# Splitting each batch's routed-row scatter on the GPSIMD queue into two halves issued at different times

A Trainium2 kernel in raw Bass, reviewed for correctness before it was run.

## The reference

~~~python
import numpy as np
import jax
import jax.numpy as jnp
def _softmax(x, axis=-1):
    return jax.nn.softmax(x, axis=axis)
def _gelu(x):
    return jax.nn.gelu(x, approximate=True)
def _silu(x):
    return jax.nn.silu(x)
def _sigmoid(x):
    return jax.nn.sigmoid(x)
def _layernorm(x, axis=-1, eps=1e-05):
    m = jnp.mean(x, axis=axis, keepdims=True)
    v = jnp.var(x, axis=axis, keepdims=True)
    return (x - m) / jnp.sqrt(v + eps)
def _scatter_add(tgt, idx, src, axis=0):
    return tgt.at[idx].add(src)
def _segment_sum(src, seg, n):
    return jax.ops.segment_sum(src, seg, n)
kernel_name = 'mk_prb_d1_jaxref_r8_336b27'
def setup_inputs(seed: int=0):
    np.random.seed(seed)
    _w = jnp.asarray
    def _L0_attn_setup():
        import jax, jax.numpy as jnp
        import numpy as np
        EPS = 1e-06
        def _rmsnorm(x, scale):
            var = jnp.mean(jnp.square(x), axis=-1, keepdims=True)
            return x * jax.lax.rsqrt(var + EPS) * scale
        key = jax.random.key(seed)
        ks = jax.random.split(key, 6)
        B, S, D, H, Dh = (2, 256, 128, 16, 64)
        x = jax.random.normal(ks[0], (B, S, D), dtype=jnp.float32)
        norm_scale = jnp.ones((D,), dtype=jnp.float32)
        wq = jax.random.normal(ks[1], (D, H, Dh), dtype=jnp.float32) / np.sqrt(D)
        wk = jax.random.normal(ks[2], (D, H, Dh), dtype=jnp.float32) / np.sqrt(D)
        wv = jax.random.normal(ks[3], (D, H, Dh), dtype=jnp.float32) / np.sqrt(D)
        w_out = jax.random.normal(ks[4], (H, Dh, D), dtype=jnp.float32) / np.sqrt(H * Dh)
        b_out = jnp.zeros((D,), dtype=jnp.float32)
        return {'x': x, 'norm_scale': norm_scale, 'wq': wq, 'wk': wk, 'wv': wv, 'w_out': w_out, 'b_out': b_out}
    _L0_attn_in = _L0_attn_setup()
    def _L0_ffn_setup():
        import jax, jax.numpy as jnp
        import numpy as np
        EMB, HID, E, TOPK = (128, 512, 8, 2)
        key = jax.random.key(seed)
        ks = jax.random.split(key, 10)
        s = 0.02
        return {'x': jax.random.normal(ks[0], (4, 256, EMB), jnp.float32), 'rw1': s * jax.random.normal(ks[1], (EMB, HID), jnp.float32), 'rb1': jnp.zeros((HID,), jnp.float32), 'rw2': s * jax.random.normal(ks[2], (HID, E), jnp.float32), 'rb2': jnp.zeros((E,), jnp.float32), 'w1': s * jax.random.normal(ks[3], (E, EMB, HID), jnp.float32), 'b1': jnp.zeros((E, HID), jnp.float32), 'w2': s * jax.random.normal(ks[4], (E, HID, EMB), jnp.float32), 'b2': jnp.zeros((E, EMB), jnp.float32)}
    _L0_ffn_in = _L0_ffn_setup()
    _d = {'L0_attn_x': _L0_attn_in['x'], 'L0_attn_norm_scale': _L0_attn_in['norm_scale'], 'L0_attn_wq': _L0_attn_in['wq'], 'L0_attn_wk': _L0_attn_in['wk'], 'L0_attn_wv': _L0_attn_in['wv'], 'L0_attn_w_out': _L0_attn_in['w_out'], 'L0_attn_b_out': _L0_attn_in['b_out'], 'L0_ffn_rw1': _L0_ffn_in['rw1'], 'L0_ffn_rb1': _L0_ffn_in['rb1'], 'L0_ffn_rw2': _L0_ffn_in['rw2'], 'L0_ffn_rb2': _L0_ffn_in['rb2'], 'L0_ffn_w1': _L0_ffn_in['w1'], 'L0_ffn_b1': _L0_ffn_in['b1'], 'L0_ffn_w2': _L0_ffn_in['w2'], 'L0_ffn_b2': _L0_ffn_in['b2']}
    _x0 = _d['L0_attn_x']
    _d['L0_attn_x'] = jax.random.normal(jax.random.fold_in(jax.random.key(seed), 1), (16, 512, 128), dtype=_x0.dtype)
    del _x0
    return _d
def reference(L0_attn_x, L0_attn_norm_scale, L0_attn_wq, L0_attn_wk, L0_attn_wv, L0_attn_w_out, L0_attn_b_out, L0_ffn_rw1, L0_ffn_rb1, L0_ffn_rw2, L0_ffn_rb2, L0_ffn_w1, L0_ffn_b1, L0_ffn_w2, L0_ffn_b2):
    def _L0_attn_ref(x, norm_scale, wq, wk, wv, w_out, b_out):
        import jax, jax.numpy as jnp
        import numpy as np
        EPS = 1e-06
        def _rmsnorm(x, scale):
            var = jnp.mean(jnp.square(x), axis=-1, keepdims=True)
            return x * jax.lax.rsqrt(var + EPS) * scale
        dtype = x.dtype
        softmax_dtype = jnp.float32
        h = _rmsnorm(x, norm_scale)
        q = jnp.einsum('bsd,dhe->bshe', h, wq)
        k = jnp.einsum('bsd,dhe->bshe', h, wk)
        v = jnp.einsum('bsd,dhe->bshe', h, wv)
        head_dim = q.shape[-1]
        scale = head_dim ** (-0.5)
        q = (q * scale).astype(softmax_dtype)
        kf = k.astype(softmax_dtype)
        weights = jnp.einsum('bqhd,bkhd->bhqk', q, kf)
        weights = jax.nn.softmax(weights, axis=-1).astype(dtype)
        new_vals = jnp.einsum('bhqk,bkhd->bqhd', weights, v).astype(dtype)
        out = jnp.einsum('bqhe,hed->bqd', new_vals, w_out) + b_out
        return out
    def _L0_ffn_ref(x, rw1, rb1, rw2, rb2, w1, b1, w2, b2):
        import jax, jax.numpy as jnp
        import numpy as np
        EMB, HID, E, TOPK = (128, 512, 8, 2)
        B, S, D = x.shape
        logits = jax.nn.silu(jnp.einsum('bsd,dh->bsh', x, rw1) + rb1)
        logits = jnp.einsum('bsh,he->bse', logits, rw2) + rb2
        k_logits, k_index = jax.lax.top_k(logits, TOPK)
        k_prob = jax.nn.softmax(k_logits, axis=-1)
        xf = x.reshape(B * S, D)
        k_index_f = k_index.reshape(B * S, TOPK)
        k_prob_f = k_prob.reshape(B * S, TOPK)
        out = jnp.zeros_like(xf)
        for e in range(E):
            we = jnp.sum(jnp.where(k_index_f == e, k_prob_f, 0.0), axis=-1)
            h = jax.nn.silu(xf @ w1[e] + b1[e]) @ w2[e] + b2[e]
            out = out + we[:, None] * h
        return out.reshape(B, S, D)
    x = L0_attn_x
    xn = _layernorm(x, axis=-1)
    x = x + _L0_attn_ref(xn, L0_attn_norm_scale, L0_attn_wq, L0_attn_wk, L0_attn_wv, L0_attn_w_out, L0_attn_b_out) + _L0_ffn_ref(xn, L0_ffn_rw1, L0_ffn_rb1, L0_ffn_rw2, L0_ffn_rb2, L0_ffn_w1, L0_ffn_b1, L0_ffn_w2, L0_ffn_b2)
    return x
_drawn_inputs = setup_inputs
def setup_inputs(seed=0):
    import zlib
    import numpy as np
    out = dict(_drawn_inputs(seed))
    spreads = {'L0_attn_norm_scale': (1.0, 0.2),
     'L0_attn_b_out': (0.0, 0.1),
     'L0_ffn_rb1': (0.0, 0.277),
     'L0_ffn_rb2': (0.0, 0.1),
     'L0_ffn_b1': (0.0, 0.46),
     'L0_ffn_b2': (0.0, 0.1)}
    factors = {}
    for name, (base, spread) in spreads.items():
        noise = np.random.default_rng([zlib.crc32(name.encode()), seed]).standard_normal(out[name].shape)
        drawn = base * np.exp(spread * noise) if base else spread * noise
        out[name] = jnp.asarray(drawn.astype(out[name].dtype))
    for name, factor in factors.items():
        out[name] = (out[name] * factor).astype(out[name].dtype)
    return out
~~~

## The kernel before

This version passed the check below.

Parts that the change does not touch are left out, as marked.

~~~python
import itertools
from contextlib import ExitStack
import numpy as np
import concourse.bass as bass
from concourse import mybir
F32 = mybir.dt.float32
F32R = mybir.dt.float32r
I32 = mybir.dt.int32
U32 = mybir.dt.uint32
ALU = mybir.AluOpType
ACT = mybir.ActivationFunctionType
AX = mybir.AxisListType
P = 128
D = 128
S = 512
H = 16
DH = 64
HP = H // 2
QT = S // P
E = 8
HID = 512
NC = HID // P
GB = 2 * HP
GH = 4
STEPS = 8
RING = 12
PRB = 3
BIG = 1.0e30
ROW = 132
WARM = 12
WSPLIT = 24
LOADS = "id wk0 wk1 wq0 wq1 wv0 wv1 ns r10 rb1 r2 rb2 consts tri wo bo tiles bias".split()
SEMS = (["load_" + name for name in LOADS] + """
# ... lines 34 to 62 left out
def block_kernel(nc, x, wq, wk, wv, wout, ns, bout, rw1, rb1, rw2, rb2, w1, w2, bias, brows, ident, tri, consts, out):
    T = x.shape[0]
    NB = T // S
    UNITS = 4 * NB
    TIMES = 4 * UNITS
    REGION = T + S
    NT = (2 * T) // S + E - 1
    EARLY = NB // 2
    FIRST = EARLY * GB + 11
    LAST = NB - 1
    with ExitStack() as ctx:
        def sb(name, shape, dt=F32, to=ctx):
            return to.enter_context(nc.sbuf_tensor(name, shape, dt))
        xin = sb("xin", [P, 3, QT, D])
        idn = sb("idn", [P, P])
        TRI = sb("TRI", [P, P])
        ONES = sb("ONES", [P, P])
        CON = sb("CON", [P, 3, QT * E])
        TILES = sb("TILES", [P, NT])
        WQ = sb("WQ", [P, H * DH])
        WK = sb("WK", [P, 2, H * DH], F32R)
        WV = sb("WV", [P, H * DH])
        WO = sb("WO", [P, HP, D])
# ... lines 86 to 88 left out
        NS = sb("NS", [P, 1])
        BO = sb("BO", [P, 1])
        HALF = sb("HALF", [P, 2 * QT])
# ... lines 92 to 95 left out
        HR = sb("HR", [P, QT, D])
        TOK = sb("TOK", [P, NB * QT], I32)
        HF = sb("HF", [P, S])
        HFS = sb("HFS", [P, 2, S], F32R)
        V4 = sb("V4", [P, 2, S // 32, 2 * DH])
        QS = sb("QS", [P, 2, GH, S // 2])
        KS = sb("KS", [P, 2, GH, S])
        PR = sb("PR", [P, PRB, 2, S])
        PT = sb("PT", [P, 2, S // 32, 32 * RING])
        NM = sb("NM", [P, 4, 2])
        junk = sb("junk", [1, 4])
        RS = sb("RS", [P, 2, 2, STEPS])
        RI = sb("RI", [P, 2, 32])
        RT = sb("RT", [P, 2, 32])
        RB = sb("RB", [P, GH, S // 2])
        OT = sb("OT", [P, GH, S // 2])
        acc = sb("acc", [P, QT, D])
        LG = sb("LG", [P, QT, E])
        gt = sb("gt", [P, 8, QT, E])
        gm = sb("gm", [P, 8, QT])
        PM = sb("PM", [P, 2, QT + 1, E])
        IDX = sb("IDX", [P, 3, 2, QT], U32)
        BIN = sb("BIN", [P, E, 16])
        BT = sb("BT", [P, 3, 16])
        IDW = sb("IDW", [P, 4, QT, 2])
# ... lines 121 to 124 left out
        REG = sb("REG", [1, 2 * NT + E], I32)
        PAD = sb("PAD", [P, QT, ROW])
        with ExitStack() as routing:
            XQ = sb("XQ", [P, 2, QT, D], F32, routing)
            XR = sb("XR", [P, 3, 2, QT, ROW], F32, routing)
            XT = sb("XT", [P, S], F32, routing)
            R1 = sb("R1", [P, HID], F32, routing)
            R2 = sb("R2", [P, NC, 32], F32, routing)
            HS = sb("HS", [P, NC, S], F32, routing)
            TH = sb("TH", [P, 2, S], F32, routing)
            LG4 = sb("LG4", [P, S], F32, routing)
            RAW = sb("RAW", [P, 2, 512], F32, routing)
            SPL = sb("SPL", [P, 2, 2, 512], F32R, routing)
        E1 = sb("E1", [P, 2, 2, 512], F32R)
        E2 = sb("E2", [P, 2, 512])
        XG = sb("XG", [P, 2, QT, ROW])
        X2 = sb("X2", [P, 2, 2, S], F32R)
        HH = sb("HH", [P, 2, NC, S])
        ZT = sb("ZT", [P, 2, S])
        B2 = sb("B2", [P, 3, D])
        YS = sb("YS", [P, 2, QT, D])
        l_rows = nc.dram_tensor("l_rows", (2, GH, 2 * STEPS, 32), F32, kind="Internal").ap()
        slots = nc.dram_tensor("slots", (E * REGION + (E - 1) * S, ROW), F32, kind="Internal").ap()
        w_tab = nc.dram_tensor("w_tab", (E, P, 2 * 512), F32, kind="Internal").ap()
        b_tab = nc.dram_tensor("b_tab", (E, P, 16), F32, kind="Internal").ap()
        pairs = [ctx.enter_context(nc.psum_tensor(f"pair{i}", [P, 2, 512], F32)) for i in range(4)]
        bank = [pairs[i // 2][:, i % 2, :] for i in range(8)]
        ring = Ring()
        sem = {name: ctx.enter_context(nc.semaphore("s_" + name)) for name in SEMS}
# ... lines 154 to 164 left out
        SLOTS = sorted([FIRST + 12 * k for k in range(NT - (UNITS - FIRST // 4 - 1))] + [4 * u + 2 for u in range(FIRST // 4 + 1, UNITS)])
        PLAN = {G: [] for G in range(TIMES + 8)}
        LATE = {G: [] for G in range(TIMES + 8)}
# ... lines 168 to 180 left out
        ADDED = {}
        ADDS = []
# ... lines 183 to 191 left out
        BEFORE = {name: ADDED[ADDS[k - 1][0]] if k else 0 for k, (name, _) in enumerate(ADDS)}
# ... lines 193 to 454 left out
        BANK = ring.of
# ... lines 456 to 804 left out
                step = STEPS * g + s
                act.wait_ge(sem["dve_max"], step + 1)
                if step >= PRB:
                    act.wait_ge(sem["dve_tr"], step - PRB + 1)
                elif step == PRB - 1:
                    act.wait_ge(sem["pe_warm"], WARM)
                if g >= 2:
                    act.wait_ge(sem["dve_ri"], g - 1)
                at = place_of(g, s)[1]
                for r in range(2):
                    act.do.activation(PR[:, step % PRB, r, :], bank[2 * (s % 2) + r], ACT.Exp, bias=NM[:, step % 4, r:r + 1],
                                      accum_out=RS[:, g % 2, r, at:at + 1]).then_inc(sem["act_exp"])
            def values(g, t):
                act.wait_ge(sem["pe_V"], 4 * g + t + 1)
                if g >= 2:
                    act.wait_ge(sem["pe_PV"], 2 * (g - 1))
                act.do.copy(V4[:, g % 2, 4 * t:4 * t + 4, :].rearrange("p k e -> p (k e)"), bank[BANK["V", g, t]]).then_inc(sem["act_V"])
            def logits(r):
                act.wait_ge(sem["pe_lg"], r + 1)
                act.wait_ge(sem["load_rb2"], 16)
                act.wait_ge(sem["pe_lgT"], r)
                act.do.activation(LG4[:], bank[BANK["lg", r]], ACT.Identity, bias=RB2[:], scale=0.5).then_inc(sem["act_lgs"])
            def attending(G):
                b, h = divmod(G, GB)
                u, k = divmod(G, 4)
                g, first = u // 2 + 1, u % 2 * 2
                if k == 3 and g < 2 * NB:
                    if G >= 8 * NB and not alone(G):
                        keys(g, first)
                    if not alone(G):
                        keys(g, first + 1)
                    values(g, first)
                    values(g, first + 1)
                if G < 2:
                    values(0, 2 * G)
                    values(0, 2 * G + 1)
            def router(r, c):
                ps = bank[BANK["r1", r, c]]
                act.wait_ge(sem["pe_r1"], NC * r + c + 1)
                act.wait_ge(sem["dve_rb1h"], 1)
                if c >= 2 or r:
                    act.wait_ge(sem["pool_hs"], NC * r + c - 1)
                act.do.activation(TH[:, c % 2, :], ps, ACT.Tanh, bias=RB1H[:, c:c + 1], scale=0.5).then_inc(sem["act_th"])
                act.wait_ge(sem["load_rb1"], 16)
                act.wait_ge(sem["pe_lg"], r)
                act.wait_ge(sem["pool_wlo"], 2)
                act.do.activation(HS[:, c, :], ps, ACT.Identity, bias=RB1[:, c:c + 1]).then_inc(sem["act_hz"])
            def second(r):
                act.wait_ge(sem["dve_gate"], 15 * r + 14)
                act.do.activation(gm[:, 5], gm[:, 4], ACT.Tanh, scale=0.5).then_inc(sem["act_tanh"])
            def route(G):
                r, h = divmod(G, 8)
                if r >= NB:
                    return
                if h in (2, 3):
                    router(r, 2 * h - 4)
                    router(r, 2 * h - 3)
                if h == 6:
                    logits(r)
                if r + 1 < NB and h == 7:
                    turn_x(r + 1)
            def split_raw(n):
                act.wait_ge(*side("raw", n))
                if n >= 2:
                    act.wait_ge(*side("tab", n - 2))
                act.do.copy(SPL[:, n % 2, 0], RAW[:, n % 2]).then_inc(sem["act_shi"])
            def splitting(G):
                n, ph = divmod(G - WSPLIT, 2)
                if ph == 0 and 0 <= n - 1 < E:
                    split_raw(n - 1)
            def rows_high(i):
                act.wait_ge(sem["pe_xg"], i + 1)
                act.wait_ge(sem["pe_h1"], NC * (i - 1))
                act.do.copy(X2[:, i % 2, 0], bank[BANK["xg", i]]).then_inc(sem["act_xh"])
            def biases(i):
                return sem[f"bt_{i % 3}"], 32 * (i // 3 + 1)
            def expert_in(i, c):
                n = i * NC + c
                ps = bank[BANK["h1", i, c]]
                act.wait_ge(sem["pe_h1"], n + 1)
                act.wait_ge(*biases(i))
                if n >= 2:
                    act.wait_ge(sem["dve_s"], n - 1)
                act.do.activation(ZT[:, n % 2], ps, ACT.Tanh, bias=BT[:, i % 3, 8 + c:9 + c], scale=0.5).then_inc(sem["act_zt"])
                act.wait_ge(sem["pe_w2"], i - 1)
                act.do.activation(HH[:, i % 2, c], ps, ACT.Identity, bias=BT[:, i % 3, c:c + 1]).then_inc(sem["act_zz"])
            def experts(G):
                for i, what, *c in PLAN[G]:
                    if what == "turn":
                        rows_high(i)
                    if what == "h":
                        expert_in(i, c[0])
            act.wait_ge(sem["dve_junk"], 1)
            act.do.activation(junk[:, 1:2], junk[:, 0:1], ACT.Exp)
            for c in range(2):
                weight_high(c)
            split_h(0)
            queries(0, 0)
            queries(0, 1)
            for c in range(GH):
                keys(0, c)
            for G in range(TIMES + 8):
                u, k = divmod(G, 4)
                if G == 1:
                    turn_x(0)
                if u < UNITS:
                    probs(u, 2 * k)
                    if k == 2 and u + 1 < UNITS:
                        queries(u + 1, 0)
                        queries(u + 1, 1)
                    if k == 3 and (G < 8 * NB or alone(G)) and u // 2 + 1 < 2 * NB:
                        keys(u // 2 + 1, u % 2 * 2)
                    if alone(G) and u // 2 + 1 < 2 * NB:
                        keys(u // 2 + 1, u % 2 * 2 + 1)
                    probs(u, 2 * k + 1)
                if G % GB == 10 and G // GB + 1 < NB:
                    split_h(G // GB + 1)
                if G % 8 == 3 and 0 < G // 8 <= NB:
                    second(G // 8 - 1)
                attending(G)
                splitting(G)
                route(G)
                experts(G)
        @block.gpsimd
        def _(eng):
            pool = Engine(eng)
            def power(r):
                pool.wait_ge(sem["dve_var"], 2 * r + 2)
                pool.wait_ge(sem["pool_half"], 1)
                pool.do.tensor_tensor(sqo[:, r], sqi[:], HALF[:], ALU.pow).then_inc(sem["pool_pow"])
            def weight_low(c):
                pool.wait_ge(sem["act_whi"], c + 1)
                pool.wait_ge(sem[f"load_wk{c}"], 16)
                pool.do.tensor_tensor(WK[:, 1, c * 512:(c + 1) * 512], HS[:, c], WK[:, 0, c * 512:(c + 1) * 512],
                                      ALU.subtract).then_inc(sem["pool_wlo"])
            def split_h(b):
                pool.wait_ge(sem["act_hh"], b + 1)
                pool.wait_ge(sem["pe_k"], 8 * b)
                pool.wait_ge(sem["dve_hf"], b + 1)
                pool.do.tensor_tensor(HFS[:, 1], HF[:], HFS[:, 0], ALU.subtract).then_inc(sem["pool_hl"])
            def attention_rows(b):
                mean = mv[:, b, :, 0:1].to_broadcast(full)
                rr = sqo[:, b, QT:2 * QT].unsqueeze(2).to_broadcast(full)
                pool.wait_ge(sem["dve_mv"], QT * b + QT)
                pool.wait_ge(*x_in(b))
                pool.wait_ge(sem["pe_hT"], b)
                pool.do.tensor_tensor(HR[:], xin[:, b % 3], mean, ALU.subtract).then_inc(sem["pool_hc"])
                pool.wait_ge(sem["pool_hc"], b)
                pool.wait_ge(sem["pool_pow"], b + 1)
                pool.do.tensor_tensor(HR[:], HR[:], rr, ALU.mult).then_inc(sem["pool_hr"])
            def routed_rows(r):
                mean = mv[:, r, :, 0:1].to_broadcast(full)
                rx = sqo[:, r, 0:QT].unsqueeze(2).to_broadcast(full)
                a, c = (XR[:, r % 3, k, :, 0:D] for k in range(2))
                pool.wait_ge(sem["dve_mv"], QT * r + QT)
                pool.wait_ge(*side("xq", r))
                if r >= 3:
                    pool.wait_ge(sem[f"sc_{r % 3}"], 128 * (r // 3))
                    pool.wait_ge(sem["pe_xT"], r - 2)
                pool.do.tensor_tensor(c, XQ[:, r % 2], mean, ALU.subtract).then_inc(sem["pool_xc"])
                pool.wait_ge(sem["pool_xc"], r + 1)
                pool.wait_ge(sem["pool_pow"], r + 1)
                pool.do.tensor_tensor(a, c, rx, ALU.mult).then_inc(sem["pool_xr"])
                pool.wait_ge(sem["pool_xr"], 2 * r + 1)
                pool.do.tensor_tensor(c, c, rx, ALU.mult).then_inc(sem["pool_xr"])
                pool.wait_ge(sem["pool_spare"], 1)
                for k in range(2):
                    pool.do.iota(XR[:, r % 3, k, :, D:D + 1].bitcast(I32), [[P, QT], [0, 1]], base=r * S,
                                 channel_multiplier=1).then_inc(sem["pool_tok"])
            def finish(b):
                if EARLY <= b < LAST:
                    for t in range(QT):
                        pool.wait_ge(sem["dve_sum"], b + 1)
                        pool.wait_ge(sem["pool_TOK"], 1)
                        added_before(("st", b))
                        pool.do.indirect_dma_start(
                            out, bass.IndirectOffsetOnAxis(ap=TOK[:, b * QT + t:b * QT + t + 1].bitcast(U32), axis=0),
                            xin[:, b % 3, t, :], None, compute_op=ALU.add).then_inc(sem["sadd"], 16)
            def added_before(name):
                if BEFORE[name]:
                    pool.wait_ge(sem["sadd"], BEFORE[name])
                else:
                    for b in range(EARLY - 3, EARLY):
                        pool.wait_ge(sem[f"st_{b % 3}"], 16 * (b // 3 + 1))
                    pool.wait_ge(sem["base"], 16)
                    pool.wait_ge(sem["spare_out"], 16)
            def attending(G):
                b, h = divmod(G, GB)
                if h == 7 and b:
                    finish(b - 1)
                if h == (1 if b else 7) and b + 1 < NB:
                    attention_rows(b + 1)
                if h == 10 and b + 1 < NB:
                    split_h(b + 1)
            def router(r, c):
                pool.wait_ge(sem["act_th"], NC * r + c + 1)
                pool.wait_ge(sem["act_hz"], NC * r + c + 1)
                pool.do.tensor_tensor(TH[:, c % 2, :], TH[:, c % 2, :], HS[:, c, :], ALU.mult).then_inc(sem["pool_tz"])
                pool.wait_ge(sem["pool_tz"], NC * r + c + 1)
                pool.do.tensor_tensor(HS[:, c, :], HS[:, c, :], TH[:, c % 2, :], ALU.add).then_inc(sem["pool_hs"])
            def scatter(r, behind):
                for k, t in itertools.product(range(2), range(QT)):
                    pool.wait_ge(sem["dve_gate"], 15 * r + 15)
                    pool.wait_ge(sem["pool_tok"], 2 * r + 2)
                    pool.wait_ge(sem["pool_xr"], 2 * r + 2)
                    if behind:
                        pool.wait_ge(sem["pe_PV"], behind)
                    pool.do.indirect_dma_start(
                        slots, bass.IndirectOffsetOnAxis(ap=IDX[:, r % 3, k, t:t + 1], axis=0), XR[:, r % 3, k, t, :],
                        None).then_inc(sem[f"sc_{r % 3}"], 16)
            def route(G):
                r, h = divmod(G, 8)
                if r == NB and h == 4:
                    scatter(r - 1, 0)
                if r >= NB:
                    return
                if h in (2, 3):
                    router(r, 2 * h - 4)
                    router(r, 2 * h - 3)
                if r + 1 < NB:
                    if h == 5:
                        power(r + 1)
                        routed_rows(r + 1)
                if r and h == 6:
                    scatter(r - 1, 2 * r + 1)
            def splitting(G):
                n, ph = divmod(G - WSPLIT, 2)
                if ph == 0 and 0 <= n - 1 < E:
                    n -= 1
                    pool.wait_ge(sem["act_shi"], n + 1)
                    if n >= 2:
                        pool.wait_ge(*side("tab", n - 2))
                    pool.do.tensor_tensor(SPL[:, n % 2, 1], RAW[:, n % 2], SPL[:, n % 2, 0],
                                          ALU.subtract).then_inc(sem["pool_slo"])
            def notes(i):
                pool.wait_ge(*side("rows", i))
                if i >= 4:
                    pool.wait_ge(sem["sadd"], ADDED["sadd", i - 4])
                pool.do.tensor_copy(IDW[:, i % 4], XG[:, i % 2, :, D:D + 2]).then_inc(sem["pool_idw"])
            def add_rows(i, start):
                pool.wait_ge(sem["dve_ys"], i + 1)
                added_before(("sadd", i))
                if start:
                    pool.wait_ge(sem["dve_max"], start)
                for t in range(QT):
                    pool.do.indirect_dma_start(
                        out, bass.IndirectOffsetOnAxis(ap=IDW[:, i % 4, t, 0:1].bitcast(U32), axis=0), YS[:, i % 2, t, :], None,
                        compute_op=ALU.add).then_inc(sem["sadd"], 16)
            def experts(G):
                if G % 4 == 2 and G > 2:
                    for i, what, *c in PLAN[G - 3]:
                        if what == "back":
                            add_rows(i, 2 * G + 1)
                for i, what, *c in PLAN[G]:
                    if what == "turn":
                        notes(i)
                    if what == "back" and G % 4 != 3:
                        add_rows(i, 0)
            pool.do.memset(HALF[:], -0.5).then_inc(sem["pool_half"])
            power(0)
            pool.do.memset(XR[:].rearrange("p a k t d -> p (a k t) d")[:, :, D:ROW], 0.0).then_inc(sem["pool_spare"])
            pool.wait_ge(sem["dve_hc"], QT)
            weight_low(0)
            split_h(0)
            weight_low(1)
            routed_rows(0)
            pool.do.memset(PAD[:], 0.0).then_inc(sem["pool_pad0"])
            pool.wait_ge(sem["pool_pad0"], 1)
            pool.do.iota(PAD[:, :, D:D + 1].bitcast(I32), [[P, QT], [0, 1]], base=T, channel_multiplier=1).then_inc(sem["pool_pad"])
            pool.do.iota(TOK[:], [[P, NB * QT]], base=0, channel_multiplier=1).then_inc(sem["pool_TOK"])
            for G in range(TIMES + 8):
                attending(G)
                if G == 10:
                    pool.wait_ge(sem["load_bias"], 16)
                    pool.do.tensor_scalar(BIN[:, :, 8:16], BIN[:, :, 0:8], 0.5, None, ALU.mult).then_inc(sem["pool_bhalf"])
                splitting(G)
                experts(G)
                route(G)
        @block.sync
        def _(eng):
            sp = Engine(eng)
            def load(name, dst, src):
                sp.do.dma_start(dst, src).then_inc(sem["load_" + name], 16)
            def load_x(b):
                if b < NB:
                    if b >= 3:
                        if b - 3 < EARLY:
                            sp.wait_ge(sem[f"st_{b % 3}"], 16 * (b // 3))
                        else:
                            sp.wait_ge(sem["sadd"], ADDED["st", b - 3])
                    sp.do.dma_start(xin[:, b % 3], xv[b]).then_inc(sem[f"x_{b % 3}"], 16)
            def load_q(r):
                if r < NB:
                    if r >= 2:
                        sp.wait_ge(sem["pool_xc"], r - 1)
                        sp.wait_ge(sem["dve_bn"], QT * (r - 2) + QT)
                    sp.do.dma_start(XQ[:, r % 2], xv[r]).then_inc(sem[f"xq_{r % 2}"], 16)
            def spread(u):
                done = sem[f"rrow_{u % 2}"]
                sp.wait_ge(sem["dve_rt"], u + 1)
                if u >= 2:
                    sp.wait_ge(*side("RB", u - 2, 32))
                for c in range(4):
                    sp.do.dma_start(l_rows[u % 2][c], RT[32 * c:32 * c + 2 * STEPS, u % 2]).then_inc(done, 16)
                sp.wait_ge(done, 64 * (u // 2 + 1))
                if u:
                    sp.wait_ge(sem["dve_OT"], 2 * u)
                for r in range(2):
                    sp.do.dma_start(RB[DH * r:DH * r + DH], l_rows[u % 2][:, STEPS * r:STEPS * r + STEPS].rearrange("c s q -> c (s q)")
                                    .unsqueeze(0).to_broadcast([DH, GH, S // 2])).then_inc(sem[f"RB_{u % 2}"], 16)
            def finish(b):
                if b < EARLY or b == LAST:
                    sp.wait_ge(sem["dve_sum"], b + 1)
                    sp.do.dma_start(ov[b], xin[:, b % 3]).then_inc(sem[f"st_{b % 3}"], 16)
            def attending(G):
                b, g = divmod(G, GB)
                if g == 7 and b:
                    finish(b - 1)
                if g == 14 and b:
                    sp.wait_ge(sem["dve_max"], 2 * G + 1)
                    load_x(b + 2)
            def starting(G):
                if G == 11:
                    sp.wait_ge(sem["pool_bhalf"], 1)
                    sp.wait_ge(sem["load_bias"], 16)
                    sp.do.dma_start(b_tab.rearrange("e p c -> p e c"), BIN[:]).then_inc(sem["b_tab"], 16)
                if G == 13:
                    sp.wait_ge(sem["pool_pad0"], 1)
                    sp.do.dma_start(out[T:T + S].rearrange("(t p) d -> p t d", p=P), PAD[:, :, 0:D]).then_inc(sem["spare_out"], 16)
                if 14 <= G < 14 + E - 1:
                    k = G - 14
                    sp.wait_ge(sem["pool_pad"], 1)
                    sp.do.dma_start(slots[E * REGION + k * S:E * REGION + (k + 1) * S].rearrange("(t p) d -> p t d", p=P),
                                    PAD[:]).then_inc(sem["pads"], 16)
                if G == 22:
                    sp.do.dma_start(out[EARLY * S:T], x[EARLY * S:T]).then_inc(sem["base"], 16)
            def splitting(G):
                n, ph = divmod(G - WSPLIT, 2)
                if ph == 0 and 0 <= n < E:
                    src = w1[:, n * 512:(n + 1) * 512]
                    if n >= 2:
                        sp.wait_ge(sem["pool_slo"], n - 1)
                    sp.do.dma_start(RAW[:, n % 2], src).then_inc(sem[f"raw_{n % 2}"], 16)
                if ph == 1 and 0 <= n - 1 < E:
                    n -= 1
                    sp.wait_ge(sem["pool_slo"], n + 1)
                    sp.do.dma_start(w_tab[n].rearrange("p (a c) -> p a c", a=2),
                                    SPL[:, n % 2].bitcast(F32)).then_inc(sem[f"tab_{n % 2}"], 16)
            def scattered():
                for r in (LAST, LAST - 1, LAST - 2):
                    sp.wait_ge(sem[f"sc_{r % 3}"], 128 * (r // 3 + 1))
            def pads(ex):
                sp.wait_ge(sem["dve_tot"], 14)
                sp.wait_ge(sem["pool_pad"], 1)
                scattered()
                r = sp.do.value_load(REG[:, 2 * NT + ex:2 * NT + ex + 1], min_val=0, max_val=E * REGION - S)
                sp.do.dma_start(slots[bass.ds(r, S)].rearrange("(t p) d -> p t d", p=P), PAD[:]).then_inc(sem["pads"], 16)
            def fetch_rows(i):
                sp.wait_ge(sem["pads"], 16 * (2 * E - 1))
                if i >= 2:
                    sp.wait_ge(sem["pe_xg"], i - 1)
                    sp.wait_ge(sem["pool_idw"], i - 1)
                row = sp.do.value_load(REG[:, NT + i:NT + i + 1], min_val=0, max_val=E * REGION + (E - 2) * S)
                sp.do.dma_start(XG[:, i % 2], slots[bass.ds(row, S)].rearrange("(t p) d -> p t d", p=P)).then_inc(sem[f"rows_{i % 2}"], 16)
            def routed():
                sp.wait_ge(sem["dve_tot"], 14)
                sp.wait_ge(sem["pe_lg"], LAST + 1)
                scattered()
            def fetch_in(i):
                routed()
                sp.wait_ge(*side("tab", E - 1))
                sp.wait_ge(*side("tab", E - 2))
                sp.wait_ge(sem["b_tab"], 16)
                if i >= 2:
                    sp.wait_ge(sem["pe_h1"], NC * (i - 1))
                if i >= 3:
                    sp.wait_ge(sem["act_zz"], NC * (i - 2))
                    sp.wait_ge(sem["dve_y"], i - 2)
                ex = sp.do.value_load(REG[:, i:i + 1], min_val=0, max_val=E - 1)
                sp.do.dma_start(E1[:, i % 2].rearrange("p a c -> p (a c)").bitcast(F32),
                                w_tab[bass.ds(ex, 1)].rearrange("a p c -> p (a c)")).then_inc(sem[f"e1_{i % 2}"], 16)
                sp.do.dma_start(BT[:, i % 3], b_tab[bass.ds(ex, 1)].rearrange("a p c -> p (a c)")).then_inc(sem[f"bt_{i % 3}"], 16)
                sp.do.dma_start(B2[:, i % 3], brows[bass.ds(ex, 1)].to_broadcast([P, D])).then_inc(sem[f"bt_{i % 3}"], 16)
            def fetch_out(i):
                routed()
                if i >= 2:
                    sp.wait_ge(sem["pe_w2"], i - 1)
                ex = sp.do.value_load(REG[:, i:i + 1], min_val=0, max_val=E - 1)
                sp.do.dma_start(E2[:, i % 2], w2[bass.ds(ex, 1)].rearrange("a p c -> p (a c)")).then_inc(sem[f"e2_{i % 2}"], 16)
            def counting(G):
                k = G - 8 * NB
                if 4 <= k < 8:
                    pads(2 * k - 8)
                    pads(2 * k - 7)
                if k == 5:
                    fetch_in(0)
                if k == 8:
                    fetch_rows(0)
                    fetch_rows(1)
            def experts(G):
                for i, what, *c in PLAN[G]:
                    if what == "h" and c[0] == 0:
                        if i + 1 < NT:
                            fetch_in(i + 1)
                        fetch_out(i)
                        if i + 2 < NT:
                            fetch_rows(i + 2)
            load_x(0)
            load_q(0)
            load("id", idn[:], ident)
            for c in range(2):
                cols = slice(c * 512, (c + 1) * 512)
                load(f"wk{c}", HS[:, c], wk[:, cols])
                load(f"wq{c}", WQ[:, cols], wq[:, cols])
                if c == 0:
                    load("ns", NS[:], ns)
                load(f"wv{c}", WV[:, cols], wv[:, cols])
            load("r10", R1[:], rw1)
            load_q(1)
            load("rb1", RB1[:], rb1)
            load("r2", R2[:].rearrange("p a b -> p (a b)"), rw2)
            load("rb2", RB2[:], rb2)
            load_x(1)
            load("consts", CON[:].rearrange("p a b -> p (a b)"), consts[:, 0:3 * QT * E])
            load("tri", TRI[:], tri)
# ... lines 1230 to 1262 left out
def arrange(a):
    f = np.ascontiguousarray
    x = a["L0_attn_x"]
    T = x.shape[0] * x.shape[1]
    nt = (2 * T) // S + E - 1
    lane = np.tile(np.arange(E, dtype=np.float32), QT)
    consts = np.concatenate([lane, lane + 64, lane * (T + S), np.arange(1, nt + 1, dtype=np.float32)])
    b1 = a["L0_ffn_b1"].reshape(E, NC, P).transpose(0, 2, 1)
    return {
# ... lines 1272 to 1288 left out
        "consts": f(np.tile(consts, (P, 1))),
    }
def kernel(**inputs):
# ... lines 1292 to 1296 left out
    args = [nc.dram_tensor(f"in_{n}", v.shape, F32, kind="ExternalInput").ap() for n, v in arrays.items()]
    args.append(nc.dram_tensor("out_0", (shape[0] * shape[1] + S, D), F32, kind="ExternalOutput").ap())
# ... lines 1299 to 1302 left out
~~~

## The change

Each routed batch sends its rows to the expert slots with eight indirect DMAs, previously issued back to back at one point of the loop. The change gives `scatter` a `k` argument. The first-choice rows of batch r-1 still go out at step 6 of round r, and the second-choice rows follow at step 2 of the next round, each behind its own `pe_PV` mark. Descriptor generation on the Pool queue then comes in two shorter bursts, while the last batch still sends both halves at once.

~~~diff
--- before.py
+++ after.py
@@ -1001,10 +1001,10 @@
                 pool.wait_ge(sem["act_hz"], NC * r + c + 1)
                 pool.do.tensor_tensor(TH[:, c % 2, :], TH[:, c % 2, :], HS[:, c, :], ALU.mult).then_inc(sem["pool_tz"])
                 pool.wait_ge(sem["pool_tz"], NC * r + c + 1)
                 pool.do.tensor_tensor(HS[:, c, :], HS[:, c, :], TH[:, c % 2, :], ALU.add).then_inc(sem["pool_hs"])
-            def scatter(r, behind):
-                for k, t in itertools.product(range(2), range(QT)):
+            def scatter(r, k, behind):
+                for t in range(QT):
                     pool.wait_ge(sem["dve_gate"], 15 * r + 15)
                     pool.wait_ge(sem["pool_tok"], 2 * r + 2)
                     pool.wait_ge(sem["pool_xr"], 2 * r + 2)
                     if behind:
@@ -1014,9 +1014,12 @@
                         None).then_inc(sem[f"sc_{r % 3}"], 16)
             def route(G):
                 r, h = divmod(G, 8)
                 if r == NB and h == 4:
-                    scatter(r - 1, 0)
+                    scatter(r - 1, 0, 0)
+                    scatter(r - 1, 1, 0)
+                if r > 1 and h == 2:
+                    scatter(r - 2, 1, 2 * r)
                 if r >= NB:
                     return
                 if h in (2, 3):
                     router(r, 2 * h - 4)
@@ -1025,9 +1028,9 @@
                     if h == 5:
                         power(r + 1)
                         routed_rows(r + 1)
                 if r and h == 6:
-                    scatter(r - 1, 2 * r + 1)
+                    scatter(r - 1, 0, 2 * r + 1)
             def splitting(G):
                 n, ph = divmod(G - WSPLIT, 2)
                 if ph == 0 and 0 <= n - 1 < E:
                     n -= 1
~~~

## The check

The check is the build for the chip, then a run in the instruction-level simulator with its race detector on. The run must end, and the outputs must be finite and agree with the reference within bounds. The ways it can end:

A. it passes
B. a data race: two accesses to the same memory (SBUF, PSUM or DRAM) that nothing orders, a PSUM bank conflict among them
C. a semaphore race: a wait that different increments can meet, or an increment or clear that is not ordered with a wait and can change what the wait sees
D. deadlock or hang: instructions wait on each other for ever, whether the build finds the cycle, the simulator stops, or the run times out
E. NaN or inf turns up in an output or on the way
F. wrong values: finite, but they differ from the reference by more than the check allows
G. a read of memory that was never written or still holds another tile's data, or an access out of bounds
H. the build refuses the kernel: no space, an operand or instruction that the hardware rules do not allow, or a check of the builder such as low-precision accumulation
I. the chip stops the program with an error

## The review, before the run

Numbers: T = 8192, NB = 16, UNITS = 64, TIMES = 256. Pool calls `route(G)` for G = 0..263, so `r` runs 0..32.

**Steady state, r = 2..16.** Batch q sends k=0 at G = 8q+14 and k=1 at G = 8q+18.
- XR reuse: `routed_rows(q+3)` runs at G = 8q+21 and waits `sc_{q%3}` for 128*(q//3+1). All eight increments are issued before it in Pool order, so there is no self-deadlock and no ambiguous wait.
- `pe_PV`: the new mark `2 * r` at G = 8r+2 names unit 2r-1, which ends at 8r-1. The old mark 2r+1 at 8r+6 names unit 2r, which ends at 8r+3. The lag is the same three steps.
- IDX has three slots, like XR. Its writer is not shown, but the DVE gate of batch q+3 should follow `routed_rows(q+3)` through the logits.
- Router order: the scatter now precedes `router(r, 0)` at h == 2, which only costs time.
- r = 16: k=1 of batch 14 goes at G = 130, and both halves of batch 15 at G = 132. `sc_0` then totals 6 × 128 = 768, exactly what `scattered()` waits for.

**After the last batch.** The new test `if r > 1 and h == 2:` stands before `if r >= NB: return` and has no upper limit.
- r = 17, G = 138: `scatter(15, 1, 34)` runs. Its waits (`dve_gate` 240, `pool_tok` 32, `pool_xr` 32, `pe_PV` 34) can all be met. Second-choice rows of batch 15 are sent again.
- r = 18, G = 146: `scatter(16, 1, 36)` waits for `dve_gate` >= 15*16+15 = 255. Sixteen batches give 15 each, 240 in all. Pool can never pass, so the version cannot finish.

**What the repeated scatter touches, before that hang.**
- DRAM: it rewrites the `slots` rows of the first send. SP's later `fetch_rows` reads of `slots` wait for no increment of the repeat.
- SBUF source: XR belongs to the `routing` stack, which is closed before E1 and the other expert buffers are allocated. Assuming the freed space is reused from its base, XQ takes bytes 0–4095 per partition and `XR[:, 0, 1]` takes 6208–8319. E1 covers 0–8191, so `E1[:, 1]` is 4096–8191, and `E2[:, 0]` starts at 8192. Both overlap the source.
- Ordering: `fetch_in(1)` and `fetch_out(0)` write those buffers from SP around the first tile, and the slot list starts at FIRST = 139. `routed()` waits only for `sc_0` >= 768, which the first send already supplies. Nothing waits for the further 64, so the repeated read and the SP writes are unordered.
- Semaphore: `sc_0` can now reach 832. If the 16s of the repeat are not ordered after SP's wait for 768, that wait may no longer be tied to one set of increments.

**Which shows first.** SP reaches `fetch_in(1)` without needing Pool at G = 146. The overlapping accesses therefore happen before all engines run dry. A detector that goes by ordering should object to the memory accesses, either the repeated `slots` write or the XR/E1 overlap. A detector that needs the accesses to overlap in time would leave the wait for 255 to end the run as a hang. The semaphore report is a third possibility at the same place.

**Safe.** Shapes and slices are valid for every `r` (indices are taken mod 3). The build should see nothing illegal. The numerics of the intended scatters are unchanged.

Least trust: `if r > 1 and h == 2:` in Pool's `route`. It needs `r <= NB`.

A 1%, B 43%, C 16%, D 37%, E 0%, F 1%, G 1%, H 1%, I 0%

Forecast: B

## The result

The version read memory that it had not written, or went out of bounds.

~~~text
RuntimeError: Attempt to read data for sbuf tensor XR (id: 58) accessed memory that's potentially conflicting with
  - E1 (line 75, 
~~~

## The repair

A later version passed the same check. Against the failing version:

~~~diff
--- before.py
+++ after.py
@@ -1011,19 +1011,19 @@
                         pool.wait_ge(sem["pe_PV"], behind)
                     pool.do.indirect_dma_start(
                         slots, bass.IndirectOffsetOnAxis(ap=IDX[:, r % 3, k, t:t + 1], axis=0), XR[:, r % 3, k, t, :],
                         None).then_inc(sem[f"sc_{r % 3}"], 16)
             def route(G):
                 r, h = divmod(G, 8)
                 if r == NB and h == 4:
                     scatter(r - 1, 0, 0)
                     scatter(r - 1, 1, 0)
-                if r > 1 and h == 2:
+                if 1 < r <= NB and h == 2:
                     scatter(r - 2, 1, 2 * r)
                 if r >= NB:
                     return
                 if h in (2, 3):
                     router(r, 2 * h - 4)
                     router(r, 2 * h - 3)
                 if r + 1 < NB:
                     if h == 5:
                         power(r + 1)
~~~

## Why

**The fault.** The new line `if r > 1 and h == 2:` in Pool's `route` stands before `if r >= NB: return`. It has to stand there, because batch 14's second half is due at r = 16 = NB. The old line `if r and h == 6:` stood behind that return, which also kept it from later rounds. The new line has no upper limit of its own.

With T = 8192, NB is 16 and TIMES is 256. The loop `for G in range(TIMES + 8)` runs G from 0 to 263, so `r` reaches 32. The condition therefore also holds at r = 17 to 32, which is sixteen calls that nobody needs.

**Order of events.**
- At G = 130 (r = 16) `scatter(14, 1, 32)` is the intended second half of batch 14. At G = 132 both halves of batch 15 go out. Every routed row has then been issued once.
- SP's `scattered()` waits for those completions. For `sc_0` the sum is 768, six batches of 128. Once the sums are met, SP may load expert weights into E1 through `fetch_in`.
- XR was allocated on the `routing` stack, which closes before `E1 = sb("E1", [P, 2, 2, 512], F32R)`. The two tensors share SBUF, as the tool's message confirms. The sharing is sound only while no instruction reads XR after E1 takes the bytes.
- At G = 138 (r = 17, h = 2) Pool runs `scatter(15, 1, 34)`, a second send of batch 15's second choice. Its source is `XR[:, r % 3, k, t, :]` with slot 0 and k = 1. Its waits ask for the counts that the first send of batch 15 already waited for, and for `pe_PV` 34, which the attention reaches.

The simulator then finds XR read over memory that conflicts with E1, and stops. If freed space is reused from its base, this source lies at bytes 6208–8319 of the partition and `E1[:, 1]` at 4096–8191.

The next extra call, `scatter(16, 1, 36)` at G = 146, waits for `dve_gate` at 255. The wait values give 15 per batch, so 16 batches reach 240. Pool would hang there if the run got that far (not run).

**The repair.** Its one changed line is `if 1 < r <= NB and h == 2:`. It keeps r = 2 to 16, which is batches 0 to 14, and batch 15 keeps its own pair of calls at r = NB, h = 4. Every half is sent exactly once, and no scatter that reads XR is issued after the completions that `scattered()` counts. The waits, the buffers and the allocation are unchanged, and this version passed.

This cures the fault rather than silencing the check, because the stray DMAs are gone. It removes the repeated `slots` writes and the wait for 255 as well. The bound must be `<= NB`: with `< NB` batch 14's second half would never be sent, `sc_2` would stop at 576, and `scattered()` waits for 640 (not run).

**Not settled.** The message is cut after E1, so it does not show whether E2 or other tensors are also listed. It names neither the trip nor `t`. G = 138 follows from the loop and from the wait for 255. The writers of `dve_gate` and the contents of `PLAN` are in lines left out.

## On a chip

Yes, by the code: an unneeded DMA would copy whatever the bytes hold at that time, possibly expert weights, over batch 15's second-choice rows in `slots`, and Pool would later wait for a `dve_gate` count that never comes. The Trainium skill's page "Debugging Trainium Hangs" lists unsatisfiable semaphore waits as a cause of hangs; neither effect was run on a chip.

## The review in hindsight

The review named the cause but chose another letter. It found that `if r > 1 and h == 2:` "has no upper limit", counted the first stray call to G = 138, and placed E1 over the bytes of `XR[:, 0, 1]`. It also gave the right repair, `r <= NB`.

The step that went wrong is "A detector that goes by ordering should object to the memory accesses, either the repeated `slots` write or the XR/E1 overlap." It took for granted that the overlap would be reported as two unordered accesses. Under "Which shows first" it named only a race, a semaphore report and a hang, and it left letter G at 1%.

G's own wording covers a read of memory that "still holds another tile's data". The code shows how that case can arise: XR is allocated under `with ExitStack() as routing:`, the stack ends, and `E1 = sb(...)` follows. A read through XR after E1 has been filled is a read of another tensor's data, whether or not anything orders the two. That check had to be set beside the race detector before choosing.

## What to carry to other kernels

When a delayed half of a job is moved past the end of its batches, work out the last trip on which its condition holds, over the whole range of the outer loop. A call placed before an early return loses the bound that the return gave and needs its own. Where a buffer's space is handed to a later tensor, list every instruction that can still read or write the old one. A late read there can be refused as reading another tensor's memory, before any race or hang is reported.
